# A change to a kernel

A Trainium2 kernel in raw Bass. Each change is traced through the code before it is run; then its result is given, and at the end why.

## The inputs

From the reference program:

~~~python
kernel_name = 'mk_perceiver_d2_seqx_r8_117eb7'
~~~

The reference program's inputs, by name, type and shape:

~~~text
x: float32 [2, 128, 128]
ctx_1024: float32 [2, 2048, 128]
mask_BxS2_ik0: int32 [2, 2048]
L0_xattn_Wq: float32 [128, 128]
L0_xattn_bq: float32 [128]
L0_xattn_Wk: float32 [128, 128]
L0_xattn_bk: float32 [128]
L0_xattn_Wv: float32 [128, 128]
L0_xattn_bv: float32 [128]
L0_xattn_Wo: float32 [128, 128]
L0_xattn_bo: float32 [128]
L0_attn_Wq: float32 [128, 128]
L0_attn_Wk: float32 [128, 128]
L0_attn_Wv: float32 [128, 128]
L0_attn_Wo: float32 [128, 128]
L0_ffn_Wr: float32 [128, 8]
L0_ffn_br: float32 [8]
L0_ffn_W1: float32 [8, 128, 512]
L0_ffn_b1: float32 [8, 512]
L0_ffn_W2: float32 [8, 512, 128]
L0_ffn_b2: float32 [8, 128]
L1_xattn_Wq: float32 [128, 128]
L1_xattn_Wkv: float32 [128, 256]
L1_xattn_Wproj: float32 [128, 128]
L1_xattn_bproj: float32 [128]
L1_attn_W_in: float32 [128, 512]
L1_attn_b_in: float32 [512]
L1_attn_conv_w: float32 [256, 1, 4]
L1_attn_conv_b: float32 [256]
L1_attn_W_bc: float32 [256, 512]
L1_attn_b_bc: float32 [512]
L1_attn_log_decay: float32 [256]
L1_attn_W_out: float32 [256, 128]
L1_attn_b_out: float32 [128]
L1_ffn_w_gate: float32 [512, 128]
L1_ffn_w_up: float32 [512, 128]
L1_ffn_w_down: float32 [128, 512]
~~~

## The kernel

This version passes the check below. Parts that the changes do not touch are left out, as marked.

~~~python
import concourse.bass as bass
from concourse import mybir
from contextlib import ExitStack
import numpy as np
ALU = mybir.AluOpType
ACT = mybir.ActivationFunctionType
AX = mybir.AxisListType
F32 = mybir.dt.float32
BF16 = mybir.dt.bfloat16
I32 = mybir.dt.int32
U32 = mybir.dt.uint32
P = 128
B = 2
H, DH = 16, 8
G = 4
J = H // G
CTX = 2048
NT = CTX // P
NS = 2
E, SLOTS, CAP = 8, 32, 20
HC = 4
EPS = 1e-5
SCALE = DH ** -0.5
NEG = -1e30
WARM = dict(start=9, A_norm=3, B_norm=4, C_norm=9, D_norm=8, E_conv=4, E_gate=2, E_norm=12)
ZEROED = 11
MAGIC = 1.5 * 2 ** 23
VG = H // G * 32 + DH
LAST = (1, 2, 3, 0)
def columns(**widths):
    at, out = 0, {}
    for name, w in widths.items():
        out[name] = (at, at + w)
        at += w
    return out, at
FIRST, FIRST_W = columns(wq=P, wk=P, wv=P, bq=1, bk=1, ctx=B * P)
CONST, CONST_W = columns(ident=P, causal=P, causalT=P, before=P, cos=P, sin=P, scaled=J, row=J, row16=J * G, slot=SLOTS, tile=1,
                         batch=B, expert=E)
CONSTB, CONSTB_W = columns(ident=P, causal=P, causalT=P, before=P)
SELF, SELF_W = columns(wq=P, wqs=P, wk=P, wks=P, wv=P, wo=P)
ROWS, ROWS_W = columns(bv=P, bo=P, br=E, bproj=P, bout=P, cb=P)
MOE, MOE_W = columns(wr=E, b1=E * HC, b2=2 * P)
CROSS, CROSS_W = columns(wq=P, wk=P, wv=P, wo=P)
SCAN, SCAN_W = columns(win=4 * P, bin=4, cw=8, cb=2, bbc=4, ld=2, wout=2 * P, wbc=8 * P)
FFN, FFN_W = columns(gate=4 * P, up=4 * P, down=4 * P)
def program(nc, d):
    with ExitStack() as ctx:
        def sb(name, shape, dt=F32):
            return ctx.enter_context(nc.sbuf_tensor(name, shape, dt))
        def ps(name, shape, dt=F32):
            return ctx.enter_context(nc.psum_tensor(name, shape, dt))
        made = {}
        def sem(name):
            if name not in made:
                made[name] = ctx.enter_context(nc.semaphore(name))
            return made[name]
        EACH = dict(kt=(0, 1, 3), kb=(0, 0, 0), mj=(0, 0, 0), os=(0, 0, 0), z=(0, 0, 0), att=(0, 0, 0), attT=(0, 0, 0),
                    at=(0, 0, 0), mq=(0, 2, 4), qb=(0, 0, 0), qs=(0, 4, 8), ks=(0, 4, 8),
                    ex=(0, 4, 8))
        def upto(p, name, n, unit=0):
            return n if unit >= B else EACH.get(name, (0, 2, 4))["ABD".index(p[0])] + n
        X = sb("X", [P, B, P])
# ... lines 63 to 75 left out
        def part(t, table, name):
            a, b = table[name]
            return t[:, a:b]
        def tile(t, b):
            return t[:, b * P:(b + 1) * P]
        ident = part(const, CONST, "ident")
        identb = part(constb, CONSTB, "ident")
        headed = part(const, CONST, "scaled")
        rowed = part(const, CONST, "row")
        rowed16 = part(const, CONST, "row16")
        ones = sb("ones", [P, P])
        fours = sb("fours", [1, P])
        onesb = sb("onesb", [P, P], BF16)
        neghalf = sb("neghalf", [P, B])
        stats = sb("stats", [P, B, 6])
        mv = sb("mv", [P, B, 2])
        veps = sb("veps", [P, B])
        rstd = sb("rstd", [P, B])
        xn = sb("xn", [P, B, P])
        xnT = sb("xnT", [P, B * P])
        QT = sb("QT", [P, B, P])
        KT = sb("KT", [P, B * NS, P])
        QB = sb("QB", [P, B, J, P])
        KB = sb("KB", [P, B * NS, J, P])
        rope = sb("rope", [P, 2, 2, P])
        VA = sb("VA", [P, B, G * VG])
        VB = sb("VB", [P, B, G * VG])
        oneg = sb("oneg", [P, G * 40])
        VX = sb("VX", [P, B * NS, H, 32])
        MX = sb("MX", [P, B, NS, G, J])
        R = sb("R", [P, B, G, 32])
        EX = sb("EX", [P, B, J, P])
        PX = sb("PX", [P, B * NS, G, J * P])
        OS = sb("OS", [P, B, G * P])
        RSUM = sb("RSUM", [P, B, H])
        MQ = sb("MQ", [P, B, 32])
        RC = sb("RC", [P, B, P])
        att = sb("att", [P, B, H, DH])
        AT = sb("AT", [P, B, P])
        blocks = PX[:, :, :, :].rearrange("p u g n -> p (u g n)").rearrange("p (a j k) -> p a j k", j=NS * J, k=P)
        PR = blocks[:, 0:4]
        PT = blocks[:, 4:8]
# ... lines 118 to 141 left out
        gkeep = sb("gkeep", [1, P])
        gbias = sb("gbias", [P, P], BF16)
        gKB = sb("gKB", [P, J, P])
        gV = sb("gV", [P, H, DH + 1])
        gm = sb("gm", [P, H])
        gmt = sb("gmt", [P, H])
        gmn = sb("gmn", [P, H])
        gal = sb("gal", [P, H])
        gacc = sb("gacc", [P, H, DH + 1])
        gsc = sb("gsc", [P, H, DH + 1])
        grd = sb("grd", [P, H])
        lg = sb("lg", [P, B, E])
# ... lines 154 to 170 left out
        ysb = sb("ysb", [P, B, 2, P])
        upad = sb("upad", [P, 2, B, P + 3])
        conv = sb("conv", [P, B, P])
        th = sb("th", [P, 2, B * P])
# ... lines 175 to 178 left out
        st = sb("st", [P, 2, B * P])
        decay = sb("decay", [P, 2, B, P])
        avec = sb("avec", [P, 4])
        taps = sb("taps", [P, 4, P])
# ... lines 183 to 206 left out
        S = banks[:, 0:4, :]
        T = banks[:, 4:6, :]
        O = banks[:, 6, :]
        D = banks[:, 7, :]
        def bank(half, g):
            return banks[:, 4 * half + g, :]
        def quarter(t, g):
            return t[32 * g:32 * g + 32]
# ... lines 215 to 248 left out
                            e.dma_start(gctx[:, :], d["ctxT"][:, b, bass.ds(t * P, P)]).then_inc(sem(f"gctx_in{b}"), 16)
                            e.dma_start(gmask[:, :], d["mask"][b:b + 1, bass.ds(t * P, P)]).then_inc(sem(f"gmask_in{b}"), 16)
            for b in range(B):
                e.wait_ge(sem("x_out"), b + 1)
                e.dma_start(d["out"][b], X[:, b, :]).then_inc(sem("stored"), 16)
            e.wait_ge(sem("stored"), 32)
        @block.gpsimd
        def _(e):
            e.memset(neghalf[:, :], -0.5).then_inc(sem("pool_const"), 1)
            e.memset(ones[:, :], 1.0).then_inc(sem("pool_const"), 1)
            e.memset(fours[:, :], 4.0).then_inc(sem("pool_const"), 1)
            e.memset(onesb[:, :], 1.0).then_inc(sem("pool_const"), 1)
            def power_both(n):
                e.wait_ge(sem("veps"), B * (n + 1))
                e.tensor_tensor(rstd[:, :], veps[:, :], neghalf[:, :], ALU.pow).then_inc(sem("rstd"), B)
            def power(n):
                for b in range(B):
                    e.wait_ge(sem("veps"), B * n + b + 1)
                    e.tensor_tensor(rstd[:, b:b + 1], veps[:, b:b + 1], neghalf[:, 0:1], ALU.pow).then_inc(sem("rstd"), 1)
            for t in (VA, oneg):
                e.memset(t[tuple([slice(None)] * len(t.shape))], 0.0).then_inc(sem("pool_zero"), 1)
            e.wait_ge(sem("pool_zero"), 2)
            e.memset(oneg[:, :].rearrange("p (g x) -> p g x", g=G)[:, :, 0:DH], 1.0).then_inc(sem("pool_zero"), 1)
            e.wait_ge(sem("pool_const"), 4)
            def spread_queries(p, batches):
                for b in batches:
                    e.wait_ge(sem("qt"), upto(p, "qt", b + 1))
                    e.tensor_tensor(QB[:, b, :, :], QT[:, b, :].unsqueeze(1).to_broadcast([P, J, P]),
                                    headed.unsqueeze(2).to_broadcast([P, J, P]), ALU.mult).then_inc(sem("qb"), 1)
            power(0)
            for t in (VB, VX, R, upad, decay, gV, gbias):
                n = len(t.shape)
                e.memset(t[tuple([slice(None)] * n)], 0.0).then_inc(sem("pool_zero"), 1)
            e.wait_ge(sem("pool_zero"), 5)
            e.memset(VX[:, :, :, DH:DH + 1], 1.0).then_inc(sem("pool_zero"), 1)
            e.wait_ge(sem("const_in"), 16)
            power(1)
            power(2)
            e.wait_ge(sem("late_in"), 32)
            e.tensor_scalar(bgh[:, :], part(scanw, SCAN, "bin")[:, 2:4], 0.5, None, ALU.mult).then_inc(sem("scan_const"), 1)
            e.tensor_scalar(bbc2[:, :], part(scanw, SCAN, "bbc")[:, 2:4], 2.0, None, ALU.mult).then_inc(sem("scan_const"), 1)
            for k in range(4):
                e.tensor_scalar(taps[:, k, :], ident, part(scanw, SCAN, "cw")[:, 4 + k:5 + k], None, ALU.mult)\
                    .then_inc(sem("scan_const"), 1)
            e.wait_ge(sem("wscale"), 1)
            for m in range(3):
                w = ffn[:, m * HC * P:(m + 1) * HC * P]
                if m:
                    e.wait_ge(sem("w_round"), 3 * m)
                e.tensor_scalar(wtmp[:, :], w, wscale[:, m:m + 1], MAGIC, ALU.mult, ALU.add).then_inc(sem("w_round"), 1)
                e.wait_ge(sem("w_round"), 3 * m + 1)
                e.tensor_scalar(wtmp[:, :], wtmp[:, :], MAGIC, 1.0, ALU.subtract, ALU.min).then_inc(sem("w_round"), 1)
                e.wait_ge(sem("w_round"), 3 * m + 2)
                e.tensor_scalar(wq3[:, m, :], wtmp[:, :], -1.0, None, ALU.max).then_inc(sem("w_round"), 1)
            e.wait_ge(sem("avec"), 1)
            e.wait_ge(sem("pool_zero"), ZEROED)
            for ct in range(2):
                for b in range(B):
                    e.tensor_copy(decay[:, ct, b, 1:P],
                                  avec[:, 2 + ct:3 + ct].to_broadcast([P, P - 1])).then_inc(sem("decay"), 1)
            power(3)
            spread_queries("D_", range(B))
# ... lines 311 to 313 left out
        def _(e):
# ... lines 315 to 317 left out
            def exps(p, u, half, order, bias=0.0):
                for k, g in enumerate(order):
                    e.wait_ge(sem(f"ks{u}"), upto(p, "ks", k + 1, u))
                    e.activation(PX[:, u, g, :], bank(half, g), ACT.Exp, bias=bias).then_inc(sem(f"ex{u}"), 1)
            def heads_out(p, b, source):
                e.wait_ge(sem("pv"), upto(p, "pv", b + 1))
                e.activation(OS[:, b, :], source, ACT.Copy).then_inc(sem("os"), 1)
            def heads_turned(p, b, source):
                e.wait_ge(sem("attT"), upto(p, "attT", b + 1))
                e.activation(AT[:, b, :], source, ACT.Copy).then_inc(sem("at"), 1)
            def attention(p):
                for b in range(B):
                    exps(p, b, b, range(G))
            def values_out(v, b, source):
                out = v[:, b, :].rearrange("p (g x) -> p g x", g=G)[:, :, 0:32 * J].rearrange("p g (j x) -> p g j x", j=J)
                e.activation(out[:, :, :, 0:DH], source.rearrange("p (g j d) -> p g j d", g=G, j=J), ACT.Copy)\
                    .then_inc(sem("va"), 1)
            def xn_transposed(n, b):
                e.wait_ge(sem("xn_t"), B * n + b + 1)
                e.activation(tile(xnT, b), T[:, b, 0:P], ACT.Copy).then_inc(sem("xnT"), 1)
            def queries_of_A(b):
                xn_transposed(0, b)
                e.wait_ge(sem("A_q"), b + 1)
                e.activation(QT[:, b, :], T[:, b, P:2 * P], ACT.Identity,
                             bias=part(first, FIRST, "bq")).then_inc(sem("qt"), 1)
            e.wait_ge(sem("A_k"), 1)
            e.activation(KT[:, 0:B, :].rearrange("p b k -> p (b k)"), O[:, 0:B * P], ACT.Identity,
                         bias=part(first, FIRST, "bk")).then_inc(sem("kt"), 1)
            queries_of_A(0)
            queries_of_A(1)
            e.wait_ge(sem("pool_zero"), 3)
            e.wait_ge(sem("A_v"), B)
            for b in range(B):
                values_out(VA, b, S[:, 1, b * P:(b + 1) * P])
            attention("A_")
            for b in range(B):
                xn_transposed(1, b)
                e.wait_ge(sem("B_v"), b + 1)
                if b == 0:
                    e.wait_ge(sem("pool_zero"), ZEROED)
                values_out(VB, b, T[:, b, P:2 * P])
            def weight_sums():
                e.wait_ge(sem("late_in"), 32)
                for m in range(3):
                    if m:
                        e.wait_ge(sem("wabs"), m)
                    e.activation(wjunk[:, :], ffn[:, m * HC * P:(m + 1) * HC * P], ACT.Abs,
                                 accum_out=wabs[:, m:m + 1]).then_inc(sem("wabs"), 1)
            weight_sums()
            attention("B_")
            for b in range(B):
                xn_transposed(2, b)
# ... lines 370 to 374 left out
            for s in range(B * NS):
                e.activation(VX[:, s, :, 0:DH], D[:, s * P:(s + 1) * P].rearrange("p (h d) -> p h d", d=DH),
                             ACT.Copy).then_inc(sem("va"), 1)
            e.wait_ge(sem("late_in"), 32)
            e.activation(avec[:, 0:2], part(scanw, SCAN, "ld"), ACT.Exp).then_inc(sem("decay_exp"), 1)
# ... lines 380 to 420 left out
            for k, ct in enumerate((1, 0)):
                e.wait_ge(sem("E_u"), k + 1)
                e.activation(upad[:, ct, :, 3:P + 3], S[:, ct, 0:B * P].rearrange("p (b t) -> p b t", b=B),
                             ACT.Identity, bias=part(scanw, SCAN, "bin")[:, ct:ct + 1]).then_inc(sem("E_up"), 1)
            e.wait_ge(sem("scan_const"), 1)
# ... lines 426 to 442 left out
        def _(e):
            count = [0]
            def link(ins):
                count[0] += 1
                ins.then_inc(sem("dve_step"), 1)
                e.wait_ge(sem("dve_step"), count[0])
            def step(ins):
                count[0] += 1
                ins.then_inc(sem("dve_step"), 1)
                return count[0]
            def residual(p, b):
                source = S[:, b, 0:P] if p == "C_" else bank(b, 3)[:, 0:P]
                if p == "C_":
                    e.wait_ge(sem("C_out"), b + 1)
                else:
                    e.wait_ge(sem("out"), upto(p, "out", b + 1))
                link(e.tensor_tensor(X[:, b, :], X[:, b, :], source, ALU.add))
            def moments(b):
                link(e.bn_stats(stats[:, b, :], X[:, b, :]))
                link(e.bn_aggr(mv[:, b, :], stats[:, b, :]))
                e.tensor_scalar(veps[:, b:b + 1], mv[:, b, 1:2], EPS, None, ALU.add).then_inc(sem("veps"), 1)
            def normalise(n, b):
                e.wait_ge(sem("rstd"), B * n + b + 1)
                e.tensor_scalar(xn[:, b, :], X[:, b, :], mv[:, b, 0:1], rstd[:, b:b + 1], ALU.subtract,
                                ALU.mult).then_inc(sem("xn"), 1)
            def greatest(p, u, half, out):
                for k in range(2):
                    e.wait_ge(sem(f"qs{u}"), upto(p, "qs", 2 * k + 2, u))
                    last = e.tensor_reduce(out[:, 2 * k:2 * k + 2, :],
                                           banks[:, 4 * half + 2 * k:4 * half + 2 * k + 2, :].rearrange(
                                               "p g (j k) -> p g j k", j=J), AX.X, ALU.max, negate=True)
                    last.then_inc(sem(f"mx{u}"), 1)
            def shifts(p, b, source):
                e.wait_ge(sem("mt"), upto(p, "mt", b + 1))
                e.tensor_tensor(EX[:, b, :, :], source.unsqueeze(1).to_broadcast([P, J, P]),
                                rowed.unsqueeze(2).to_broadcast([P, J, P]), ALU.mult).then_inc(sem("sh"), 1)
            def normalised(p, b, source, scale_by=None):
                e.wait_ge(sem("z"), upto(p, "z", b + 1))
                z = source.rearrange("p (h r) -> p h r", h=H)
                link(e.reciprocal(RSUM[:, b, :], z[:, :, DH]))
                r = RSUM[:, b, :].unsqueeze(2).to_broadcast([P, H, DH])
                if scale_by is None:
                    e.tensor_tensor(att[:, b, :, :], z[:, :, 0:DH], r, ALU.mult).then_inc(sem("att"), 1)
                else:
                    e.scalar_tensor_tensor(att[:, b, :, :], z[:, :, 0:DH], scale_by[:, b:b + 1], r, ALU.mult,
                                           ALU.mult).then_inc(sem("att"), 1)
            def spread_queries(p, b):
                e.wait_ge(sem("qt"), upto(p, "qt", b + 1))
                e.tensor_tensor(QB[:, b, :, :], QT[:, b, :].unsqueeze(1).to_broadcast([P, J, P]),
                                headed.unsqueeze(2).to_broadcast([P, J, P]), ALU.mult).then_inc(sem("qd"), 1)
            def greatest_of_keys(p, b):
                for k in range(2):
                    e.wait_ge(sem(f"qs{b}"), upto(p, "qs", 2 * k + 2, b))
                    e.tensor_reduce(R[:, b, 2 * k:2 * k + 2, 0:J * G],
                                    banks[:, 4 * b + 2 * k:4 * b + 2 * k + 2, :].rearrange("p g (c i) -> p g c i", i=32),
                                    AX.X, ALU.max, negate=True, apply_transpose=True).then_inc(sem(f"mx{b}"), 1)
            def shifts_of_keys(p, b, source):
                e.wait_ge(sem("mt"), upto(p, "mt", b + 1))
                e.tensor_reduce(MQ[:, b, :], source.rearrange("p (k i) -> p i k", k=G), AX.X, ALU.min)\
                    .then_inc(sem("mq"), 1)
                e.wait_ge(sem("mq"), upto(p, "mq", b + 1))
                e.tensor_tensor(EX[:, b, :, :].rearrange("p j (c i) -> p (j c) i", i=32),
                                MQ[:, b, :].unsqueeze(1).to_broadcast([P, J * G, 32]),
                                rowed16.unsqueeze(2).to_broadcast([P, J * G, 32]), ALU.mult).then_inc(sem("sh"), 1)
            def divided(p, b):
                e.wait_ge(sem("sum"), upto(p, "sum", b + 1))
                link(e.reciprocal(RC[:, b, :], bank(b, 1)[:, 0:P]))
                e.wait_ge(sem("pv"), upto(p, "pv", b + 1))
                e.tensor_tensor(AT[:, b, :], bank(b, 2)[:, 0:P], RC[:, b, :], ALU.mult).then_inc(sem("on"), 1)
            def attention(p, n, between=None, meanwhile=None):
                greatest_of_keys(p, 0)
                shifts_of_keys(p, 0, bank(1, 3)[:, 0:P])
                greatest_of_keys(p, 1)
                shifts_of_keys(p, 1, bank(0, 0)[:, 0:P])
                if between:
                    between()
                divided(p, 0)
                first_batch(p)
                normalise(n, 0)
                divided(p, 1)
                residual(p, 1)
                moments(1)
                if meanwhile:
                    meanwhile()
                normalise(n, 1)
            def first_batch(p):
                residual(p, 0)
                moments(0)
            def both_batches(p, n, factor=None):
                if factor is None:
                    e.wait_ge(sem("out"), upto(p, "out", B))
                    link(e.tensor_tensor(X[:, :, :], X[:, :, :], projected, ALU.add))
                else:
                    e.wait_ge(sem("E_out"), B)
                    link(e.scalar_tensor_tensor(X[:, :, :], S[:, 0:B, 0:P], factor, X[:, :, :], ALU.mult, ALU.add))
                for b in range(B):
                    last = e.bn_stats(stats[:, b, :], X[:, b, :])
                link(last)
                for b in range(B):
                    last = e.bn_aggr(mv[:, b, :], stats[:, b, :])
                link(last)
                e.tensor_scalar(veps[:, :], mv[:, :, 1], EPS, None, ALU.add).then_inc(sem("veps"), B)
                for b in range(B):
                    normalise(n, b)
            def second_batch(p, n, meanwhile=None):
                normalise(n, 0)
                residual(p, 1)
                moments(1)
                if meanwhile:
                    meanwhile()
                normalise(n, 1)
            e.wait_ge(sem("x_in"), 16)
            e.wait_ge(sem("const_in"), 16)
            def spread(p, t):
                e.tensor_tensor(KB[:, t, :, :], KT[:, t, :].unsqueeze(1).to_broadcast([P, J, P]),
                                headed.unsqueeze(2).to_broadcast([P, J, P]), ALU.mult).then_inc(sem("kb"), 1)
            def kept_tiles():
                e.wait_ge(sem("mask_in"), 16)
                link(e.tensor_scalar(keepm[:, :], mask[:, :], 0.0, None, ALU.not_equal))
                link(e.tensor_reduce(act32[:, :], keepm[:, :], AX.X, ALU.max))
                e.tensor_scalar(actv[:, :], part(const, CONST, "tile")[0:B * NT], act32[:, 0:1], None, ALU.mult).then_inc(sem("act"), 1)
                e.tensor_scalar(actb[:, :], part(const, CONST, "batch")[0:B * NT], act32[:, 0:1], None, ALU.mult).then_inc(sem("act"), 1)
            def kept_counts():
                e.wait_ge(sem("act_t"), 1)
                e.tensor_copy(lstin[:, :, :].rearrange("p b j -> p (b j)"), D[0:1, 0:B * NT])
                e.tensor_copy(cnti[:, :], D[0:1, B * NT:B * NT + B])
                e.tensor_reduce(most[:, :], D[0:1, B * NT:B * NT + B], AX.X, ALU.max)
                e.tensor_copy(cnt[:, :], D[:, B * NT:B * NT + B]).then_inc(sem("listed"), 1)
# ... lines 571 to 581 left out
                link(e.tensor_scalar(have[:, :, :], lst[:, :, 0:NS], 0.0, None, ALU.is_gt))
                link(e.tensor_scalar(anyk[:, :], cnt[:, :], 1.0, None, ALU.min))
                link(e.reciprocal(ranyk[:, :], anyk[:, :]))
                link(e.tensor_tensor(nanf[:, :], ranyk[:, :], anyk[:, :], ALU.mult))
            for b in range(B):
                moments(b)
            for b in range(B):
                normalise(0, b)
            kept_tiles()
            for b in range(B):
                spread_queries("A_", b)
            kept_counts()
            e.wait_ge(sem("pool_zero"), ZEROED)
            attention("A_", 1, between=tile_list)
            cs = const[:, CONST["cos"][0]:CONST["sin"][1]].rearrange("p (k t) -> p k t", k=2)
            def rotate(b):
                turned = (S[:, 0, :], S[:, 2, :]) if b == 0 else (O, D)
                for k, (source, name, out) in enumerate(zip(turned, ("B_k", "B_q"), (KT[:, b, :], QT[:, b, :]))):
                    e.wait_ge(sem(name), b + 1)
                    link(e.tensor_tensor(rope[:, k, :, :], source[:, 0:2 * P].rearrange("p (k t) -> p k t", k=2), cs,
                                         ALU.mult))
                    last = e.tensor_tensor(out, rope[:, k, 0, :], rope[:, k, 1, :], ALU.add)
                    last.then_inc(sem("kt" if k == 0 else "qt"), 1)
            for b in range(B):
                rotate(b)
                spread_queries("B_", b)
            def weight_scales():
                e.wait_ge(sem("F_wsum"), 1)
                link(e.tensor_scalar(wmean[:, :], O[:, 0:3], 1.0 / (HC * P * P), EPS, ALU.mult, ALU.max))
                e.reciprocal(wscale[:, :], wmean[:, :]).then_inc(sem("wscale"), 1)
            def decay_vector():
                e.wait_ge(sem("decay_exp"), 1)
                link(e.tensor_scalar(avec[:, 0:2], avec[:, 0:2], 1.0, None, ALU.add))
                e.reciprocal(avec[:, 2:4], avec[:, 0:2]).then_inc(sem("avec"), 1)
            def keys_of_D():
                for b in range(B):
                    for s in range(NS):
                        t = b * NS + s
                        e.wait_ge(sem("maskS_in"), 16 * B * NS)
                        link(e.tensor_scalar(keepS[:, t, :], maskS[:, t, :], 0.0, have[:, b, s:s + 1], ALU.not_equal,
                                             ALU.mult))
                        e.tensor_scalar(biasS[0:1, t, :], keepS[:, t, :], 1.0, -NEG, ALU.subtract, ALU.mult)\
                            .then_inc(sem("D_mask"), 1)
                e.wait_ge(sem("kt"), upto("D_", "kt", 1))
                for t in range(B * NS):
                    spread("D_", t)
            attention("B_", 2, meanwhile=weight_scales)
            e.wait_ge(sem("C_logits"), 1)
            L = S[:, 2, 0:B * E].rearrange("p (b e) -> p b e", b=B)
# ... lines 631 to 640 left out
            e.tensor_copy(topf[:, :, :], topi[:, :, 0:2])
            link(e.tensor_reduce(lsum[:, :], lg[:, :, :], AX.X, ALU.add))
            ex = part(const, CONST, "expert")
            for b in range(B):
                e.tensor_scalar(oh1[:, b, :], ex, topf[:, b, 0:1], None, ALU.is_equal)
            link(e.reciprocal(lmax[:, :], lsum[:, :]))
            for b in range(B):
                e.scalar_tensor_tensor(ohb[:, b, :], ex, topf[:, b, 1:2], oh1[:, b, :], ALU.is_equal, ALU.add)\
                    .then_inc(sem("C_oh"), 1)
            e.tensor_tensor(prob[:, :, :], lg[:, :, :], lmax[:, :].unsqueeze(2).to_broadcast([P, B, E]), ALU.mult)
            for b in range(B):
                last = e.scalar_tensor_tensor(oh[:, b, :], ex, topf[:, b, 1:2], oh1[:, b, :], ALU.is_equal, ALU.add)
            link(last)
            e.tensor_scalar(far[:, :, :], oh[:, :, :], 1.0, -2.0 * P, ALU.subtract, ALU.mult)
            link(e.tensor_tensor(gates[:, :, :], oh[:, :, :], prob[:, :, :], ALU.mult))
            e.wait_ge(sem("C_cnt"), 1)
            link(e.tensor_tensor(place[:, :, :], S[:, 3, 0:B * E].rearrange("p (b e) -> p b e", b=B), far[:, :, :], ALU.add))
            def over_slots(t, b):
                return t[:, b, :].unsqueeze(2).to_broadcast([P, E, SLOTS])
# ... lines 660 to 670 left out
            for i in range(4):
                e.wait_ge(sem("C_hp"), i + 1)
                e.tensor_tensor(hid[:, 2 * i:2 * i + 2, :, :].rearrange("p e h s -> p (e h) s"),
                                S[:, i, :].rearrange("p (q s) -> p q s", q=2 * HC),
                                b1[:, 2 * HC * i:2 * HC * (i + 1)].unsqueeze(2).to_broadcast([P, 2 * HC, B * SLOTS]),
                                ALU.add).then_inc(sem("C_hb"), 1)
            for b in range(B):
                e.wait_ge(sem("C_y"), b + 1)
                e.tensor_tensor(ysb[:, b, :, :].rearrange("p h c -> p (h c)"), (O, D)[b][:, 0:2 * P],
                                part(moe, MOE, "b2"), ALU.add).then_inc(sem("C_ys"), 1)
            first_batch("C_")
            second_batch("C_", 3)
            def general(b):
                n = e.value_load(cnti[0:1, b:b + 1], min_val=0, max_val=NT)
                e.memset(gm[:, :], NEG).then_inc(sem(f"g_kvs{b}"), 1)
                e.memset(gV[:, :, DH:DH + 1], 1.0)
                e.memset(gacc[:, :, :], 0.0).then_inc(sem(f"g_acc{b}"), 1)
                e.drain()
                with e.Fori(0, NT) as i:
                    with e.If(n > i):
                        e.wait_ge(sem(f"gmask_in{b}"), i * 16 + 16)
                        e.tensor_scalar(gkeep[:, :], gmask[:, :], 0.0, None, ALU.not_equal)
                        e.drain()
                        e.tensor_scalar(gbias[0:1, :], gkeep[:, :], 1.0, -NEG, ALU.subtract, ALU.mult)
                        e.wait_ge(sem(f"g_kv{b}"), i + 1)
                        e.tensor_tensor(gKB[:, :, :], T[:, 0, 0:P].unsqueeze(1).to_broadcast([P, J, P]),
                                        headed.unsqueeze(2).to_broadcast([P, J, P]), ALU.mult)
                        e.tensor_copy(gV[:, :, 0:DH], T[:, 0, P:2 * P].rearrange("p (h d) -> p h d", d=DH))\
                            .then_inc(sem(f"g_kvs{b}"), 1)
                        e.wait_ge(sem(f"g_scores{b}"), i + 1)
# ... lines 701 to 711 left out
                        for half in range(2):
                            e.wait_ge(sem(f"g_t{b}"), 2 * i + (half + 1))
                            e.tensor_copy(PT[:, half, :, :].rearrange("p j k -> p (j k)"),
                                          T[:, :, :].rearrange("p a n -> p (a n)")).then_inc(sem(f"g_ts{b}"), 1)
                        e.tensor_tensor(gsc[:, :, :], gacc[:, :, :], gal[:, :].unsqueeze(2).to_broadcast([P, H, DH + 1]),
                                        ALU.mult)
                        e.drain()
# ... lines 719 to 730 left out
            def joined(b):
                e.wait_ge(sem(f"mx{NS * b}"), upto("D_", "mx", 2, NS * b))
                e.wait_ge(sem(f"mx{NS * b + 1}"), upto("D_", "mx", 2, NS * b + 1))
                e.tensor_tensor(R[:, b, :, 0:J], MX[:, b, 0, :, :], MX[:, b, 1, :, :], ALU.min).then_inc(sem("D_mj"), 1)
# ... lines 735 to 757 left out
            for k, ct in enumerate((1, 0)):
                e.wait_ge(sem("E_th"), k + 1)
                e.scalar_tensor_tensor(su[:, ct, :], th[:, ct, :], 1.0, convs[k], ALU.add, ALU.mult).then_inc(sem("E_su"), 1)
            e.wait_ge(sem("decay"), 4)
            e.wait_ge(sem("E_thg"), 2)
            e.wait_ge(sem("scan_const"), 2)
            bbc = part(scanw, SCAN, "bbc")
            def b_of(ct):
                e.wait_ge(sem("E_b"), ct + 1)
                return step(e.tensor_scalar(bT[:, ct, :], T[:, ct, 0:B * P], 0.5, bbc[:, ct:ct + 1], ALU.mult, ALU.add))
            def scan(ct, ready):
                e.wait_ge(sem("dve_step"), ready)
                return step(e.tensor_tensor_scan(st[:, ct, :], decay[:, ct, :, :].rearrange("p b t -> p (b t)"),
                                                 bT[:, ct, :], 0.0, ALU.mult, ALU.add))
            def gate(ct, ready):
                e.wait_ge(sem("dve_step"), ready)
                return step(e.scalar_tensor_tensor(thg[:, ct, :], thg[:, ct, :], 1.0, st[:, ct, :], ALU.add, ALU.mult))
            def output(ct, ready):
                e.wait_ge(sem("dve_step"), ready)
                e.wait_ge(sem("E_c"), ct + 1)
                e.scalar_tensor_tensor(gated[:, ct, :], (O, D)[ct][:, 0:B * P], bbc2[:, ct:ct + 1], thg[:, ct, :], ALU.add,
                                       ALU.mult).then_inc(sem("E_y"), 1)
# ... lines 780 to 787 left out
            def quantise(src, peak, factor, scale, tmp, out, done):
                link(e.tensor_scalar(factor, peak, EPS, 1.0 / 127.0, ALU.max, ALU.mult))
                link(e.reciprocal(scale, factor))
                rounded = [step(e.tensor_scalar(tmp[:, b, :], src[:, b, :], scale[:, b:b + 1], MAGIC, ALU.mult, ALU.add))
                           for b in range(B)]
                for b in range(B):
                    e.wait_ge(sem("dve_step"), rounded[b])
                    e.tensor_scalar(out[:, b, :], tmp[:, b, :], MAGIC, 127.0, ALU.subtract, ALU.min).then_inc(sem(done), 1)
# ... lines 796 to 830 left out
        def _(e):
            def mm(out, lhsT, rhs, start=True, stop=True):
                return e.matmul(out, lhsT, rhs, start=start, stop=stop, skip_group_check=True)
            def norm_t(n, b):
                e.wait_ge(sem("xn"), B * n + b + 1)
                e.transpose(T[:, b, 0:P], xn[:, b, :], ident).then_inc(sem("xn_t"), 1)
            def keep_warm(where, spare=S[:, 3, :]):
                for _ in range(WARM[where]):
                    mm(spare.rearrange("p (j k) -> p j k", j=J), onesb[:, :],
                       onesb[:, :].unsqueeze(1).to_broadcast([P, J, P]))
            def query_scores(p, b, t, half, groups):
                for g in groups:
                    last = e.matmul(bank(half, g), quarter(QT, g)[:, b, :],
                                    quarter(KB, g)[:, t, :, :].rearrange("p j k -> p (j k)"), start=False, stop=True,
                                    tile_position=(32 * g, 0), skip_group_check=True)
                    last.then_inc(sem(f"qs{t}"), 1)
            def key_scores(b, t, half, groups, first):
                for g in groups:
                    e.matmul(bank(half, g), quarter(KT, g)[:, t, :],
                             quarter(QB, g)[:, b, :, :].rearrange("p j k -> p (j k)"), start=first, stop=False,
                             tile_position=(32 * g, 0), skip_group_check=True)
            def subtract(p, b, t, half, groups):
                for g in groups:
                    e.matmul(bank(half, g), quarter(ones, g)[:, :],
                             quarter(EX, g)[:, b, :, :].rearrange("p j k -> p (j k)"), start=False, stop=True,
                             tile_position=(32 * g, 0), skip_group_check=True).then_inc(sem(f"ks{t}"), 1)
            def causal(half, g, name):
                mm(bank(half, g).rearrange("p (j k) -> p j k", j=J), identb,
                   part(constb, CONSTB, name).unsqueeze(1).to_broadcast([P, J, P]), stop=False)
            def values(p, b, out, v, units, groups):
                for g in groups:
                    for t in units:
                        e.wait_ge(sem(f"ex{t}"), upto(p, "ex", (LAST.index(g) if p == "D_" and t == 3 else g) + 1, t))
                    for j in range(J):
                        for t in units:
                            last = e.matmul(out[32 * j:32 * j + 32, g * P:(g + 1) * P], v[:, t, g * J + j, :],
                                            PX[:, t, g, j * P:(j + 1) * P], start=(t == units[0]), stop=(t == units[-1]),
                                            tile_position=(0, 32 * j), skip_group_check=True)
                return last
            def turn_heads(p, b, out):
                e.wait_ge(sem("os"), upto(p, "os", b + 1))
                for g in range(G):
                    last = e.transpose(out[:, g * P:(g + 1) * P], OS[:, b, g * P:(g + 1) * P], ident)
                last.then_inc(sem("z"), 1)
            def turn_back(p, b, out):
                e.wait_ge(sem("att"), upto(p, "att", b + 1))
                e.transpose(out[:, 0:P], att[:, b, :, :].rearrange("p h d -> p (h d)"), ident).then_inc(sem("attT"), 1)
            def project(p, b, wo, brow):
                out = bank(b, 3)[:, 0:P]
                if brow is not None:
                    mm(out, ones[0:1, :], brow, stop=False)
                e.wait_ge(sem("at"), upto(p, "at", b + 1))
                mm(out, AT[:, b, :], wo, start=(brow is None)).then_inc(sem("out"), 1)
            def greatest_turned(p, b, out):
                e.transpose(out[:, 0:P], R[:, b, :, :].rearrange("p g r -> p (g r)"), ident).then_inc(sem("mt"), 1)
            def scores(p, b, groups):
                for g in groups:
                    e.matmul(bank(b, g), quarter(KT, g)[:, b, :], quarter(QB, g)[:, b, :, :].rearrange("p j k -> p (j k)"),
                             start=False, stop=False, tile_position=(32 * g, 0), skip_group_check=True)\
                        .then_inc(sem(f"qs{b}"), 1)
            def sums(p, b, g):
                e.wait_ge(sem(f"ex{b}"), upto(p, "ex", max(g + 1, 2), b))
                for j in range(J):
                    last = e.matmul(bank(b, 1)[32 * j:32 * j + 32, 0:P], oneg[:, 32 * g:32 * g + 32],
                                    PX[:, b, g, j * P:(j + 1) * P], start=(g == 0), stop=(g == G - 1),
                                    tile_position=(0, 32 * j), skip_group_check=True)
                if g == G - 1:
                    last.then_inc(sem("sum"), 1)
            def weigh(p, b, v, g):
                e.wait_ge(sem(f"ex{b}"), upto(p, "ex", max(g + 1, 3), b))
                for j in range(J):
                    last = e.matmul(bank(b, 2)[32 * j:32 * j + 32, 0:P], v[:, b, 32 * (g * J + j):32 * (g * J + j) + 32],
                                    PX[:, b, g, j * P:(j + 1) * P], start=(g == 0), stop=(g == G - 1),
                                    tile_position=(0, 32 * j), skip_group_check=True)
                if g == G - 1:
                    last.then_inc(sem("pv"), 1)
            def bias_of_projection(b, brow):
                if brow is not None:
                    mm(bank(b, 3)[:, 0:P], ones[0:1, :], brow, stop=False)
            def project_heads(p, b, wo, brow):
                e.wait_ge(sem("on"), upto(p, "on", b + 1))
                mm(bank(b, 3)[:, 0:P], AT[:, b, :], wo, start=(brow is None)).then_inc(sem("out"), 1)
            def attention(p, v, wo, brow):
                e.wait_ge(sem("qd"), upto(p, "qd", 1))
                scores(p, 0, range(G))
                e.wait_ge(sem("qd"), upto(p, "qd", 2))
                scores(p, 1, range(G - 1))
                e.wait_ge(sem("mx0"), upto(p, "mx", 2, 0))
                if p == "A_":
                    e.wait_ge(sem("listed"), 1)
                greatest_turned(p, 0, bank(1, 3))
                e.wait_ge(sem("mq"), upto(p, "mq", 1))
                causal(1, G - 1, "causalT")
                scores(p, 1, (G - 1,))
                e.wait_ge(sem("sh"), upto(p, "sh", 1))
                subtract(p, 0, 0, 0, range(G))
                e.wait_ge(sem("mx1"), upto(p, "mx", 2, 1))
                e.wait_ge(sem("ex0"), upto(p, "ex", 1, 0))
                greatest_turned(p, 1, bank(0, 0))
                e.wait_ge(sem("va"), upto(p, "va", B))
                for g in range(2):
                    sums(p, 0, g)
                e.wait_ge(sem("sh"), upto(p, "sh", 2))
                subtract(p, 1, 1, 1, range(G))
                for g in range(2, G):
                    sums(p, 0, g)
                for g in range(G):
                    weigh(p, 0, v, g)
                bias_of_projection(0, brow)
                for g in range(2):
                    sums(p, 1, g)
                for g in range(2):
                    weigh(p, 1, v, g)
                project_heads(p, 0, wo, brow)
                for g in range(2, G):
                    sums(p, 1, g)
                for g in range(2, G):
                    weigh(p, 1, v, g)
                bias_of_projection(1, brow)
                project_heads(p, 1, wo, brow)
# ... lines 951 to 957 left out
            def values_of_A(b):
                mm(S[:, 1, b * P:(b + 1) * P], tile(fctx, b), part(first, FIRST, "wv"), stop=False)
                mm(S[:, 1, b * P:(b + 1) * P], ones[0:1, :], part(rows, ROWS, "bv"), start=False).then_inc(sem("A_v"), 1)
            values_of_A(0)
            for b in range(B):
                norm_t(0, b)
            for b in range(B):
                e.wait_ge(sem("xnT"), b + 1)
                mm(T[:, b, P:2 * P], part(first, FIRST, "wq"), tile(xnT, b)).then_inc(sem("A_q"), 1)
            values_of_A(1)
            e.wait_ge(sem("constb"), 1)
            for g in (0, 2, 3):
                causal(0, g, "causalT")
            e.wait_ge(sem("va"), upto("A_", "va", B))
            causal(0, 1, "causalT")
            e.wait_ge(sem("act"), 2)
            mm(D[0:1, 0:B * NT], actv[:, :], ident[0:B * NT, 0:B * NT])
            mm(D[:, B * NT:B * NT + B], ones[0:B * NT, :], actb[:, :]).then_inc(sem("act_t"), 1)
            e.wait_ge(sem("qt"), upto("A_", "qt", B))
            e.wait_ge(sem("kt"), upto("A_", "kt", 1))
            for g in range(G - 1):
                causal(1, g, "causalT")
            e.wait_ge(sem("attn_in"), 48)
            attention("A_", VA, woA[:, :], part(rows, ROWS, "bo"))
            def projections_of_B(b):
                norm_t(1, b)
                e.wait_ge(sem("xnT"), B + b + 1)
                outs = (S[:, 0, :], S[:, 2, :]) if b == 0 else (O, D)
                for out, names, done in zip(outs, (("wk", "wks"), ("wq", "wqs")), ("B_k", "B_q")):
                    for k, w in enumerate(names):
                        last = mm(out[:, k * P:(k + 1) * P], part(selfw, SELF, w), tile(xnT, b))
                    last.then_inc(sem(done), 1)
                mm(T[:, b, P:2 * P], tile(xnT, b), part(selfw, SELF, "wv")).then_inc(sem("B_v"), 1)
# ... lines 991 to 993 left out
            for g in (1, 3):
                causal(0, g, "causalT")
            e.wait_ge(sem("kt"), upto("B_", "kt", 1))
            causal(0, 0, "causalT")
            e.wait_ge(sem("qt"), upto("B_", "qt", 1))
            causal(0, 2, "causalT")
            e.wait_ge(sem("va"), upto("B_", "va", B))
            for g in range(2):
                causal(1, g, "causalT")
            e.wait_ge(sem("kt"), upto("B_", "kt", 2))
            causal(1, 2, "causalT")
            e.wait_ge(sem("qt"), upto("B_", "qt", 2))
            attention("B_", VB, part(selfw, SELF, "wo"), None)
            e.wait_ge(sem("wabs"), 3)
            e.wait_ge(sem("moe_in"), 16)
# ... lines 1009 to 1030 left out
            e.wait_ge(sem("C_comb"), B)
            e.wait_ge(sem("va"), upto("D_", "va", B * NS))
            for b in range(B):
                for h in range(2):
# ... lines 1035 to 1079 left out
            def general(b):
                n = e.value_load(cnti[0:1, b:b + 1], min_val=0, max_val=NT)
                with e.Fori(0, NT) as i:
                    with e.If(n > i):
# ... lines 1084 to 1088 left out
                        for g in range(G):
                            mm(S[:, g, :].rearrange("p (j k) -> p j k", j=J), onesb[:, :],
                               gbias[:, :].unsqueeze(1).to_broadcast([P, J, P]), stop=False)
                            last = e.matmul(S[:, g, :], quarter(QT, g)[:, b, :],
                                            quarter(gKB, g)[:, :, :].rearrange("p j k -> p (j k)"), start=False,
# ... lines 1094 to 1109 left out
            def kept_query(b, t, half, groups):
                e.wait_ge(sem("kb"), upto("D_", "kb", t + 1))
                for g in groups:
                    e.matmul(bank(half, g).rearrange("p (j k) -> p j k", j=J), onesb[32 * g:32 * g + 1, :],
                             biasR[32 * g:32 * g + 1, t, :].unsqueeze(1).to_broadcast([1, J, P]), start=True, stop=False,
                             tile_position=(32 * g, 0), skip_group_check=True)
                query_scores("D_", b, t, half, groups)
# ... lines 1117 to 1129 left out
            for k, pair in enumerate(((0, 1), (2, 3))):
# ... lines 1131 to 1134 left out
                subtract("D_", 0, 1, 0, pair)
            e.wait_ge(sem("va"), upto("D_", "va", B * NS))
            values("D_", 0, bank(0, 0), VX, (0, 1), range(G)).then_inc(sem("pv"), 1)
            e.wait_ge(sem("D_mj"), 2)
            greatest_turned("D_", 1, bank(1, 3))
# ... lines 1140 to 1152 left out
            turn_back("D_", 0, bank(1, 2))
            values("D_", 1, bank(1, 0), VX, (2, 3), LAST[2:]).then_inc(sem("pv"), 1)
            turn_heads("D_", 1, bank(0, 1))
            turn_back("D_", 1, bank(0, 2))
# ... lines 1157 to 1223 left out
    def put(name, value):
        a, b = CONST[name]
        c[:, a:b] = value
# ... lines 1227 to 1244 left out
    def pack(table, width, parts, n=P):
        out = np.zeros((n, width), np.float32)
        for name, v in parts.items():
            a, b = table[name]
            out[:, a:b] = v
        return out
    def tiles(w, n):
        return w.reshape(n, P, -1).transpose(1, 0, 2).reshape(P, -1)
    def heads(w):
        return w.reshape(G, J, DH, P).transpose(1, 0, 2, 3).reshape(P, P)
    def cols(v, n):
        return v.reshape(n, P).T
# ... lines 1257 to 1287 left out
def kernel(**inputs):
    import concourse.bacc as bacc
    from concourse.bass_utils import run_bass_kernel_spmd
    nc = bacc.Bacc("TRN2", target_bir_lowering=False, num_devices=1)
    arrays = {f"in_{k}": v for k, v in layout({k: np.asarray(v) for k, v in inputs.items()}).items()}
    d = {k[3:]: nc.dram_tensor(k, v.shape, mybir.dt.from_np(v.dtype), kind="ExternalInput").ap()
         for k, v in arrays.items()}
    d["out"] = nc.dram_tensor("out_0", (B, P, P), F32, kind="ExternalOutput").ap()
    program(nc, d)
    r = run_bass_kernel_spmd(nc, [arrays], core_ids=[0])
    return r.results[0]["out_0"]
~~~

## The check

Each version is built for the chip and then run in the instruction-level simulator with its race detector on. The run must end, and the outputs must be finite and agree with the reference within bounds. A version can fail by a data race, a semaphore race, a deadlock, NaN or inf, wrong values, a read of memory that it has not written, or a refusal by the build. The simulator fills memory that was never written with NaN and refuses most reads of bytes that still belong to an earlier tile. The race detector takes semaphore waits and drains, with what follows from them, as order. Queue order serves between TensorE's matmuls and transposes, except in the row-tile case below; on another engine it does not order a compute instruction's write after an earlier compute instruction's read, whatever the distance. It also counts as data races, when nothing orders them, two engines on one PSUM bank and 32-partition quadrant, reads included; two matmuls from different row tiles of one tiling mode into one bank and quadrant; and two Pool instructions in which different Q7 cores both read or both write the same 16 partitions, the cores being counted from each operand's start partition. A wait on an engine's compute instruction covers its earlier compute instructions. Most reads of SBUF or PSUM bytes last written under another tensor's name are refused, padding included.

## Change 1, to the kernel above

~~~diff
--- before.py
+++ after.py
@@ -23,7 +23,7 @@
 SCALE = DH ** -0.5
 NEG = -1e30
 WARM = dict(start=9, A_norm=3, B_norm=4, C_norm=9, D_norm=8, E_conv=4, E_gate=2, E_norm=12)
-ZEROED = 11
+ZEROED = 10
 MAGIC = 1.5 * 2 ** 23
 VG = H // G * 32 + DH
 LAST = (1, 2, 3, 0)
@@ -89,7 +89,6 @@
         neghalf = sb("neghalf", [P, B])
         stats = sb("stats", [P, B, 6])
         mv = sb("mv", [P, B, 2])
-        veps = sb("veps", [P, B])
         rstd = sb("rstd", [P, B])
         xn = sb("xn", [P, B, P])
         xnT = sb("xnT", [P, B * P])
@@ -258,17 +257,20 @@
             e.memset(ones[:, :], 1.0).then_inc(sem("pool_const"), 1)
             e.memset(fours[:, :], 4.0).then_inc(sem("pool_const"), 1)
             e.memset(onesb[:, :], 1.0).then_inc(sem("pool_const"), 1)
+            e.memset(oneg[:, :], 0.0).then_inc(sem("pool_zero"), 1)
+            for t in (VA, VB, R):
+                e.memset(t[tuple([slice(None)] * len(t.shape))], 0.0).then_inc(sem("pool_zero"), 1)
+            e.wait_ge(sem("pool_zero"), 1)
+            e.memset(oneg[:, :].rearrange("p (g x) -> p g x", g=G)[:, :, 0:DH], 1.0).then_inc(sem("pool_zero"), 1)
+            e.memset(upad[:, :, :, 0:3], 0.0).then_inc(sem("pool_zero"), 1)
+            e.memset(decay[:, :, :, 0:1], 0.0).then_inc(sem("pool_zero"), 1)
             def power_both(n):
-                e.wait_ge(sem("veps"), B * (n + 1))
-                e.tensor_tensor(rstd[:, :], veps[:, :], neghalf[:, :], ALU.pow).then_inc(sem("rstd"), B)
+                e.wait_ge(sem("var"), B * (n + 1))
+                e.scalar_tensor_tensor(rstd[:, :], mv[:, :, 1], EPS, neghalf[:, :], ALU.add, ALU.pow).then_inc(sem("rstd"), B)
             def power(n):
                 for b in range(B):
-                    e.wait_ge(sem("veps"), B * n + b + 1)
-                    e.tensor_tensor(rstd[:, b:b + 1], veps[:, b:b + 1], neghalf[:, 0:1], ALU.pow).then_inc(sem("rstd"), 1)
-            for t in (VA, oneg):
-                e.memset(t[tuple([slice(None)] * len(t.shape))], 0.0).then_inc(sem("pool_zero"), 1)
-            e.wait_ge(sem("pool_zero"), 2)
-            e.memset(oneg[:, :].rearrange("p (g x) -> p g x", g=G)[:, :, 0:DH], 1.0).then_inc(sem("pool_zero"), 1)
+                    e.wait_ge(sem("var"), B * n + b + 1)
+                    e.scalar_tensor_tensor(rstd[:, b:b + 1], mv[:, b, 1:2], EPS, neghalf[:, 0:1], ALU.add, ALU.pow).then_inc(sem("rstd"), 1)
             e.wait_ge(sem("pool_const"), 4)
             def spread_queries(p, batches):
                 for b in batches:
@@ -276,10 +278,10 @@
                     e.tensor_tensor(QB[:, b, :, :], QT[:, b, :].unsqueeze(1).to_broadcast([P, J, P]),
                                     headed.unsqueeze(2).to_broadcast([P, J, P]), ALU.mult).then_inc(sem("qb"), 1)
             power(0)
-            for t in (VB, VX, R, upad, decay, gV, gbias):
-                n = len(t.shape)
-                e.memset(t[tuple([slice(None)] * n)], 0.0).then_inc(sem("pool_zero"), 1)
-            e.wait_ge(sem("pool_zero"), 5)
+            e.wait_ge(sem("qd"), upto("A_", "qd", B))
+            e.memset(VX[:, :, :, :], 0.0).then_inc(sem("pool_zero"), 1)
+            e.memset(gbias[:, :], 0.0).then_inc(sem("pool_zero"), 1)
+            e.wait_ge(sem("pool_zero"), ZEROED - 1)
             e.memset(VX[:, :, :, DH:DH + 1], 1.0).then_inc(sem("pool_zero"), 1)
             e.wait_ge(sem("const_in"), 16)
             power(1)
@@ -345,7 +347,7 @@
                          bias=part(first, FIRST, "bk")).then_inc(sem("kt"), 1)
             queries_of_A(0)
             queries_of_A(1)
-            e.wait_ge(sem("pool_zero"), 3)
+            e.wait_ge(sem("pool_zero"), 7)
             e.wait_ge(sem("A_v"), B)
             for b in range(B):
                 values_out(VA, b, S[:, 1, b * P:(b + 1) * P])
@@ -353,8 +355,6 @@
             for b in range(B):
                 xn_transposed(1, b)
                 e.wait_ge(sem("B_v"), b + 1)
-                if b == 0:
-                    e.wait_ge(sem("pool_zero"), ZEROED)
                 values_out(VB, b, T[:, b, P:2 * P])
             def weight_sums():
                 e.wait_ge(sem("late_in"), 32)
@@ -459,8 +459,7 @@
                 link(e.tensor_tensor(X[:, b, :], X[:, b, :], source, ALU.add))
             def moments(b):
                 link(e.bn_stats(stats[:, b, :], X[:, b, :]))
-                link(e.bn_aggr(mv[:, b, :], stats[:, b, :]))
-                e.tensor_scalar(veps[:, b:b + 1], mv[:, b, 1:2], EPS, None, ALU.add).then_inc(sem("veps"), 1)
+                e.bn_aggr(mv[:, b, :], stats[:, b, :]).then_inc(sem("var"), 1)
             def normalise(n, b):
                 e.wait_ge(sem("rstd"), B * n + b + 1)
                 e.tensor_scalar(xn[:, b, :], X[:, b, :], mv[:, b, 0:1], rstd[:, b:b + 1], ALU.subtract,
@@ -539,9 +538,7 @@
                     last = e.bn_stats(stats[:, b, :], X[:, b, :])
                 link(last)
                 for b in range(B):
-                    last = e.bn_aggr(mv[:, b, :], stats[:, b, :])
-                link(last)
-                e.tensor_scalar(veps[:, :], mv[:, :, 1], EPS, None, ALU.add).then_inc(sem("veps"), B)
+                    e.bn_aggr(mv[:, b, :], stats[:, b, :]).then_inc(sem("var"), 1)
                 for b in range(B):
                     normalise(n, b)
             def second_batch(p, n, meanwhile=None):
@@ -591,7 +588,7 @@
             for b in range(B):
                 spread_queries("A_", b)
             kept_counts()
-            e.wait_ge(sem("pool_zero"), ZEROED)
+            e.wait_ge(sem("pool_zero"), 7)
             attention("A_", 1, between=tile_list)
             cs = const[:, CONST["cos"][0]:CONST["sin"][1]].rearrange("p (k t) -> p k t", k=2)
             def rotate(b):
@@ -968,11 +965,11 @@
             e.wait_ge(sem("constb"), 1)
             for g in (0, 2, 3):
                 causal(0, g, "causalT")
-            e.wait_ge(sem("va"), upto("A_", "va", B))
-            causal(0, 1, "causalT")
             e.wait_ge(sem("act"), 2)
             mm(D[0:1, 0:B * NT], actv[:, :], ident[0:B * NT, 0:B * NT])
             mm(D[:, B * NT:B * NT + B], ones[0:B * NT, :], actb[:, :]).then_inc(sem("act_t"), 1)
+            e.wait_ge(sem("va"), upto("A_", "va", B))
+            causal(0, 1, "causalT")
             e.wait_ge(sem("qt"), upto("A_", "qt", B))
             e.wait_ge(sem("kt"), upto("A_", "kt", 1))
             for g in range(G - 1):
~~~

### Trace

1. Hunks, in order.
 - `ZEROED` goes from 11 to 10.
 - The SBUF tensor `veps` is removed.
 - Pool start: `oneg`, `VA`, `VB`, `R` are zeroed, then the ones of `oneg`, then `upad[..., 0:3]` and `decay[..., 0:1]`. `power` and `power_both` become one `scalar_tensor_tensor` on `mv`, behind semaphore `var`.
 - Pool after `power(0)`: a wait on `qd`, then memsets of `VX` and `gbias`, a wait for `ZEROED - 1`, and the ones of `VX`. The memset of `gV` is gone.
 - ScalarE: the wait before `VA` goes from 3 to 7; the `ZEROED` wait before `VB` goes.
 - VectorE: `moments` and `both_batches` end at `bn_aggr` with an increment of `var`; the wait before attention A goes from `ZEROED` to 7.
 - TensorE: the `va` wait and `causal(0, 1, ...)` move after the two matmuls into `D`.

2. Count of `pool_zero`. New order: `oneg` 1, `VA` 2, `VB` 3, `R` 4, ones of `oneg` 5, `upad` 6, `decay` 7, `VX` 8, `gbias` 9, ones of `VX` 10. The total of 10 equals `ZEROED`, so the printed Pool wait before the decay copies is met. The old total was 2+1+7+1 = 11, which agrees with the old constant.

3. Same-engine overwrites on Pool. Does `wait_ge(pool_zero, 1)` cover the zeroing of `oneg` before its ones? That memset is the first to increment, so yes. All increments come from one engine in issue order, and a wait on an instruction covers earlier ones, so counts 2 to 4 arriving early cannot stand in for it. For `VX`, zeroing is count 8 and the wait is `ZEROED - 1` = 9. That closes both. All of these operands start at partition 0, so each Q7 core stays on its own partitions.

4. Deadlock through the new Pool wait: `upto("A_", "qd", B)` is 0+2 = 2, since `qd` takes the default tuple. VectorE increments `qd` in `spread_queries("A_", b)`, after `normalise(0, b)` and `kept_tiles`. `normalise(0, b)` needs `rstd` 1 and 2, from `power(0)`, which stands before the new wait. `spread_queries` needs `qt`, which ScalarE makes in `queries_of_A` before its `pool_zero` wait; that needs `xn_t` and `A_q` from TensorE. On TensorE, `norm_t` and the query matmuls precede the moved lines. Nothing in that chain needs count 8. The waits for 7 are met by memsets issued before `power(0)`. No cycle.

5. TensorE move. `act` 2 is now awaited before `va`. `act` comes from `kept_tiles` on VectorE, which needs `mask_in` and `normalise(0, b)` only, so it does not depend on `va`. Does the `D` write lose an ordering that `va` gave? `D` is bank 7. Printed ScalarE reads before that point are `O` (bank 6), `T` (4, 5) and `S[:, 1]` (1). The first printed reader of `D` is `kept_counts`, behind `act_t`. So `va` protected only `S[:, 1]`, and `causal(0, 1, ...)` still follows it. The `D` matmuls use 32 rows, both at row tile 0, and neighbouring matmuls are in other banks. The `causal(1, g)` writes to banks 4 to 6 still follow `qt` and `kt`. The few lines before `values_of_A` are left out.

6. `var` counting. Each `moments` gives 1, in order b=0, b=1; `both_batches` gives 1 twice. `power(n)` waits 2n+1, 2n+2; for n=0 that is 1, 2, for n=2 it is 5, 6, for n=3 it is 7, 8. `power_both(n)` waits 2(n+1), both increments. The values equal those of the removed `veps`.

7. Is `mv` safe now that the link after `bn_aggr` is gone? VectorE reads `mv[:, b, 0:1]` in `normalise`, after `wait_ge(rstd, B*n+b+1)`; Pool signalled that after waiting `var`, so `bn_aggr` is complete. Write after read: the next `bn_aggr` on `mv[:, b]` comes after a `normalise` that waited for Pool's read of the previous value. VectorE's own read in `normalise` is also past, because `link(e.bn_stats(...))` or `link(last)` stands before every `bn_aggr`. `moments(1)` may write `mv[:, 1, :]` while Pool reads `mv[:, 0, 1:2]`: disjoint bytes.

8. `stats`: the next `bn_stats` on batch b must follow the earlier `bn_aggr` read. Between them is `normalise(n, b)`'s `rstd` wait, which follows `var`. `rstd` itself: Pool overwrites it after `var` of n+1, issued on VectorE after `normalise(n, b)`, so that read is covered. `link` counts its own increments in `count`, so removed links shift nothing.

9. Legality and value of the new Pool operation: `(mv + EPS) pow neghalf`, the operand order used by other `scalar_tensor_tensor` calls. Operands are fp32 in SBUF, shapes [P, 1] or [P, 2]; `mv[:, :, 1]` is strided with step 2. `pow` on Pool already ran through `tensor_tensor`. The Trainium skill does not say whether Pool accepts this instruction form; nothing printed refuses it. This stays a residual doubt. `neghalf` is covered by `wait_ge(pool_const, 4)` before `power(0)`.

10. Reduced zeroing. `upad` is [P, 2, B, P+3]: columns 0:3 come from Pool, and `3:P + 3` from the ScalarE activation. Nothing is left unwritten. ScalarE waited 7 (covers 6) before `VA`, so `E_up` carries that order to readers; VectorE also waited 7. `decay` column 0 is count 7, columns 1:P come from `tensor_copy`, and the scan waits `decay` 4. `gV` is [P, H, DH+1]: `general` writes `gV[:, :, DH:DH + 1]` and `gV[:, :, 0:DH]`, the whole tensor.

11. `VA`, `VB`, `oneg`, `R` under the 7s. `VB` is 3, so the removed wait before `values_out(VB, ...)` is covered by the 7 earlier on the same engine. `oneg` and `VA` reach TensorE through `va`. `R` (4) is ordered before `greatest_of_keys` by VectorE's 7.

12. `VX` and `gbias` are counts 8 to 10, above any ScalarE or VectorE wait printed now. Is ScalarE's write `VX[:, s, :, 0:DH]` unordered against the memset? ScalarE passes `xn_transposed(1, 0)`, waiting `xn_t` 3; TensorE gave that after `xn` 3; VectorE gave that after `rstd` 3; Pool issued `power(1)` after both `VX` memsets and `gbias`. A wait on Pool's instruction covers its earlier ones, so the chain holds. VectorE's write to `gbias[0:1, :]` in `general` follows the same `rstd` 3, and TensorE's reads follow VectorE. Ordered, without `ZEROED`.

13. Weighing. Counts, waits, coverage of bytes and bank order all close. The riskiest new access is Pool's read of `mv`, closed by `bn_aggr(...).then_inc(sem("var"), 1)` with the `rstd` wait in `normalise`; next is the `VX` zeroing, closed by `power(1)` following it. What remains is the instruction form on Pool and any unseen use of `veps`. The forecast is that the version passes.

Verdict before the run: it passes the check (chance of passing: 88 in 100).

### Result

The version was refused by the build.

~~~text
ValueError: I-255: Engine Pool is invalid for TensorScalarPtr instruction. Must be DVE. A scalar_tensor_tensor runs only on the Vector engine (DVE), and the compiler refuses the program. Use nc.vector.scalar_tensor_tensor
  line 1293, in kernel: program(nc, d)
  line 254, in program: @block.gpsimd
  line 280, in _: power(0)
  line 273, in power: e.scalar_tensor_tensor(rstd[:, b:b + 1], mv[:, b, 1:2], EPS, neghalf[:, 0:1], ALU.add, ALU.pow).then_inc(sem("rstd"), 1)
~~~

## Trying a fix

The build refuses `scalar_tensor_tensor` on Pool: I-255 allows it only on DVE. Line 273, in `power`, is reached from `power(0)` at line 280. The change fused `mv + EPS` and `pow` there; step 9 left that form as a doubt. `power_both` carries the same slip and needs the same cure. Pool must keep both operations so that VectorE still ends at `bn_aggr`. The printed Pool code already uses `tensor_scalar` and `tensor_tensor` with `pow`, so the repair splits the operation into these two. The sum goes into `rstd`, so the removed tensor stays removed. The second instruction reads the first one's output, so a semaphore must separate them; `veps` can count it: `B * n + b + 1`, or `B * (n + 1)` for both batches.

~~~diff
--- before.py
+++ after.py
@@ -267,9 +267,13 @@
             def power_both(n):
                 e.wait_ge(sem("var"), B * (n + 1))
-                e.scalar_tensor_tensor(rstd[:, :], mv[:, :, 1], EPS, neghalf[:, :], ALU.add, ALU.pow).then_inc(sem("rstd"), B)
+                e.tensor_scalar(rstd[:, :], mv[:, :, 1], EPS, None, ALU.add).then_inc(sem("veps"), B)
+                e.wait_ge(sem("veps"), B * (n + 1))
+                e.tensor_tensor(rstd[:, :], rstd[:, :], neghalf[:, :], ALU.pow).then_inc(sem("rstd"), B)
             def power(n):
                 for b in range(B):
                     e.wait_ge(sem("var"), B * n + b + 1)
-                    e.scalar_tensor_tensor(rstd[:, b:b + 1], mv[:, b, 1:2], EPS, neghalf[:, 0:1], ALU.add, ALU.pow).then_inc(sem("rstd"), 1)
+                    e.tensor_scalar(rstd[:, b:b + 1], mv[:, b, 1:2], EPS, None, ALU.add).then_inc(sem("veps"), 1)
+                    e.wait_ge(sem("veps"), B * n + b + 1)
+                    e.tensor_tensor(rstd[:, b:b + 1], rstd[:, b:b + 1], neghalf[:, 0:1], ALU.pow).then_inc(sem("rstd"), 1)
             e.wait_ge(sem("pool_const"), 4)
             def spread_queries(p, batches):
~~~

Both replacement forms already run on Pool, so the refusal should go. The unfinished sum in `rstd` is safe: `var` orders it after the previous `normalise`, and the next one waits for the increment of `pow`, which also covers the read of `mv`. One semaphore more is used than in the refused version. The remaining risk is a second fault hidden by the refusal, in the reduced zeroing or in left-out lines; the printed orderings close, so passing is likely. Chance of passing: 87 in 100.

The patched version passed the check.

The run confirms that the refusal is gone and that no second fault stood behind it for the check; the patched version was not run on a chip. The patch cures the fault for the check. It gives up the single Pool instruction and adds a wait between the two that replace it. No printed line calls `power_both`, so the printed code does not show whether the run covers its hunk. The add of `EPS` could also return to VectorE.

## Why change 1 failed

The rule that decides the case comes from the build's own message: an instruction form can be bound to one engine, and `scalar_tensor_tensor` belongs to the Vector engine alone. Operands, waits and counts play no part. Before the change the add of `EPS` was a `tensor_scalar` on VectorE and the power a `tensor_tensor` on Pool, so each engine issued a form that it accepts.

On a chip. The build refuses this version, so no program exists and nothing reaches a chip.

The trace in hindsight. Step 9 went wrong. It reached the deciding line but, with "nothing printed refuses it", kept only a residual doubt, so the absence of a refusal was taken nearly as permission. Its support, "`pow` on Pool already ran through `tensor_tensor`", concerns the ALU operation and not the instruction. Step 13 then named the read of `mv` as the riskiest new access and left the instruction form as a residue.

The printed code gave a sign, though not the rule. In the printed lines of the passing kernel each `scalar_tensor_tensor` (in `normalised`, `both_batches`, `gate`, `output` and the `ohb`, `oh` and `su` lines) is issued by VectorE, while the compute and memory instructions printed for Pool are `memset`, `tensor_tensor`, `tensor_scalar` and `tensor_copy`. A form new to its engine deserved the main doubt. The patched version keeps Pool to forms from that list.

To carry over. When a change fuses two operations into a `scalar_tensor_tensor`, check which engine's queue issues it: by the message it is refused on Pool, even where `tensor_tensor` with the same `ALU.pow` builds there.
